# A change to a kernel

A Trainium2 kernel in raw Bass. Each change is traced through the code before it is run; then its result is given, and at the end why.

## The inputs

From the reference program:

~~~python
kernel_name = 'mk_hybrid_d1_jaxref_r4_fb9d23'
~~~

The reference program's inputs, by name, type and shape:

~~~text
L0_attn_a_u: float32 [2, 2048, 256]
L0_attn_a_A_diag: float32 [256]
L0_attn_a_Bmat: float32 [256, 256]
L0_attn_a_Cmat: float32 [256, 256]
L0_attn_a_Dmat: float32 [256, 256]
L0_attn_a_h0: float32 [256]
L0_attn_a_ln_gamma: float32 [256]
L0_attn_a_ln_beta: float32 [256]
L0_attn_b_w_kv_down: float32 [256, 128]
L0_attn_b_w_kv_up: float32 [128, 2048]
L0_attn_b_w_q: float32 [256, 1024]
L0_attn_b_w_out: float32 [1024, 256]
L0_ffn_W_r: float32 [256, 256]
L0_ffn_W_k: float32 [256, 256]
L0_ffn_W_v: float32 [256, 256]
L0_ffn_mu_r: float32 [256]
L0_ffn_mu_k: float32 [256]
~~~

## The kernel

This version passes the check below. Parts that the changes do not touch are left out, as marked.

~~~python
from contextlib import ExitStack
import concourse.bass as bass
from concourse import mybir
ALU = mybir.AluOpType
ACT = mybir.ActivationFunctionType
AX = mybir.AxisListType
F32 = mybir.dt.float32
F32R = mybir.dt.float32r
BF16 = mybir.dt.bfloat16
P = 128
NB, T, C = 2, 2048, 256
CH = C // P
BLK = 512
NBLK = T // BLK
TPB = BLK // P
NT = T // P
NBL = NB * NBLK
NH, DH = 16, 64
NPAIR = NH // 2
RANK = 128
EPS = 1e-5
CLAMP = 1e6
MASKED = -3.0e38
WQKV = 2 * P + P + P
WPC = WQKV + C
NPROB = 4
NQ = 4
NKS, NVS = 7, 6
LEAD = 20
NDEN, QUAD = 8, 32
NG = 3
DVE_OUT = 62
MIX = [(1, 0), (1, 1), (0, 0), (0, 1)]
UNITS = [(b, p, j) for b in range(NB) for p in range(NPAIR) for j in range(NBLK)]
NU = len(UNITS)
STATS_BEFORE = {(0, 1, 0): 1, (1, 2, 0): 0}
class Waits:
    def __init__(self, engine):
        self.engine, self.seen = engine, {}
    def wait_ge(self, sem, value):
        if value > self.seen.get(sem.name, 0):
            self.seen[sem.name] = value
            self.engine.wait_ge(sem, value)
def terms(a, b):
    return [(a[0], b[0]), (a[0], b[1]), (a[1], b[0])]
class Plan:
    def __init__(self):
        self.tasks, self.bank = [], {}
        self.normal, self.stats, self.roots, self.acc = {}, {}, {}, {}
        self.n_normal = self.n_stats = self.n_roots = self.n_acc = self.step = self.turn = 0
        self.count = [0] * 8
        self.in_steps, self.done, self.chores = False, set(), []
        self.kinds, self.nth, self.masked = {}, {}, {}
        self.start, self.step_of = [], {}
        for idx in range(NU):
            self.start.append(len(self.step_of))
            for t in range(TPB * (UNITS[idx][2] + 1)):
                self.step_of[idx, t] = len(self.step_of)
        self.freed = [None] * 8
        self.phases()
    def take(self, task, *groups):
        entries = []
        for g in groups:
            free = [self.freed[b] for b in g if self.freed[b]]
            self.count[g[0]] += 1
            mark = (g[0], self.count[g[0]])
            for b in g:
                self.freed[b] = mark
            entries.append((g, free, mark))
        self.bank[task] = entries
    def any_bank(self, n):
        out = [((self.turn + i) % 8,) for i in range(n)]
        self.turn += n
        return out
    def one_bank(self):
        if self.in_steps:
            return (7,)
        self.turn += 1
        return ((7, 0, 1, 2, 3)[self.turn % 5],)
    def add(self, *task):
        kind = task[0]
        self.tasks.append(task)
        self.normal[task] = self.n_normal
        self.kinds[kind] = self.kinds.get(kind, 0) + 1
        self.nth[task] = self.kinds[kind]
        if kind in ("ssm_normal", "turn_normal"):
            self.n_normal += TPB
        elif kind in ("ssm_front", "turn"):
            self.take(task, *([(7,)] * CH if self.in_steps else self.any_bank(CH)))
        elif kind in ("tail_norm", "att_normal"):
            self.n_normal += 2
        elif kind in ("ssm_states", "ssm_output", "update"):
            self.take(task, *self.any_bank(2))
        elif kind == "products":
            self.take(task, *self.any_bank(4))
        elif kind in ("x_stats", "g_stats"):
            self.stats[task] = self.n_stats
            self.n_stats += 1
        elif kind == "inverse_std":
            self.n_roots += 1
            self.roots[task] = self.n_roots
        elif kind in ("query", "key", "value", "turn_max", "latent", "denominators", "turn_tiles", "project"):
            self.take(task, self.one_bank())
        elif kind == "maximum":
            self.take(task, (5, 6))
        elif kind == "score":
            n = 2 * (self.step_of[task[1:]] % 2)
            if task[2] >= TPB * UNITS[task[1]][2]:
                self.masked[task[1:]] = len(self.masked) + 1
            self.take(task, (n,), (n + 1,))
        elif kind == "accumulate":
            _, idx, t = task
            x0 = P * max(0, t - TPB * UNITS[idx][2])
            if t:
                self.n_acc += 2 if t == 1 and x0 else 1
            self.acc[idx, t] = self.n_acc
    def seq_stats(self, b, parts):
        out = []
        for i in range(parts):
            piece = [("x_stats", "seq", b, k) for k in range(b * NT + i * NT // parts, b * NT + (i + 1) * NT // parts)]
            if i == parts - 1:
                piece.append(("inverse_std", "seq", b, b * NT, (b + 1) * NT))
            out.append(piece)
        return out
    def add_all(self, tasks):
        for task in tasks:
            self.add(*task)
    def phases(self):
        self.first_layers()
        self.attention()
    def mixer_stats(self, b, version, parts):
        return [[(*t, version) for t in piece] for piece in self.seq_stats(b, parts)]
    def first_layers(self):
        def stats(*blocks):
            for k in range(blocks[0] * TPB, (blocks[-1] + 1) * TPB):
                self.add("x_stats", "ssm", 0, k, 0)
            self.add("inverse_std", "ssm", blocks[0], blocks[0] * TPB, (blocks[-1] + 1) * TPB, 0)
# ... lines 138 to 142 left out
        self.add("ssm_normal", 1)
        self.add("ssm_front", 1)
        self.add("mixer_weights", "a")
        for k in range(NBL + 4):
            tail, mixed, updated = k - 1, k - 2, k - 3
            if k < NBL:
                self.add("ssm_states", k)
            if 0 <= mixed < NBL:
                self.add("turn_normal", "a", mixed)
            if 0 <= updated < NBL:
                self.add("update", "a", updated)
            if 0 <= mixed < NBL:
                self.add("turn", "a", mixed)
                self.add("mix_tokens", "a", mixed)
            if 0 <= tail < NBL:
                self.add("tail_norm", tail * TPB)
                self.add("tail_norm", tail * TPB + 2)
            if k == 0:
                stats(*range(NBLK, NBL))
            if k + 2 < NBL:
                self.add("ssm_normal", k + 2)
# ... lines 164 to 170 left out
            if 0 <= mixed < NBL:
                self.add("products", "a", mixed)
                self.add("square", "a", mixed)
            for n in range(tail * TPB, (tail + 1) * TPB):
                if 0 <= tail < NBL:
                    self.add("x_stats", "seq", tail // NBLK, n, 1)
            for n in range(k * TPB, (k + 1) * TPB):
# ... lines 178 to 185 left out
                self.add("inverse_std", "seq", 0, 0, NT, 2)
                self.add("latent_weights")
                self.need("att_normal", 0, 0)
            if k == NBL:
                for t in range(0, NT // 2, 2):
                    self.need("turn_tiles", 0, t)
            if k == NBL + 1:
                for t in range(NT // 2, NT, 2):
                    self.need("turn_tiles", 0, t)
                self.need("latent", 0, 0)
                self.need("latent", 0, 1)
            if k == NBL + 2:
                self.need("latent", 0, 2)
                self.need("latent", 0, 3)
    def last_mixer(self):
        for i in range(NBL + 1):
            piece = [] if i else [("mixer_start",)]
            if 1 < i + 1 < NBL:
                piece.append(("mix_tokens", "b", i + 1))
            if i < NBL:
                piece += [("products", "b", i), ("square", "b", i)]
            yield piece
            piece = []
            for a, z in [(NBLK, NBL - 1)] if i == 0 else [(NBL - 1, NBL)] if i == 4 else []:
                piece += [("x_stats", "seq", 1, k, 3) for k in range(a * TPB, z * TPB)]
                piece.append(("inverse_std", "seq", 1, a * TPB, z * TPB, 3))
            if i + 2 < NBL:
                piece.append(("turn", "b", i + 2))
            if i + 3 < NBL:
                piece.append(("turn_normal", "b", i + 3))
            if i:
                piece.append(("update", "b", i - 1))
            yield piece
    def need(self, *task):
        if task in self.done:
            return
        self.done.add(task)
        kind = task[0]
        if kind == "turn_tiles":
            _, b, t = task
            if b:
                self.need("query", self.unit_of(b - 1, NPAIR - 1, t // TPB))
            self.need("att_normal", b, t)
        elif kind == "latent":
            _, b, j = task
            if b:
                self.need("key", self.unit_of(b - 1, NPAIR - 1, j))
                self.need("value", self.unit_of(b - 1, NPAIR - 1, j))
            for t in range(j * TPB, (j + 1) * TPB, 2):
                self.need("turn_tiles", b, t)
        elif kind in ("query", "key", "value"):
            b, p, j = UNITS[task[1]]
            self.need("latent", b, j)
            self.need("load_pair", b * NPAIR + p)
            while chores := [x for x in self.chores if x[0] == "pair_lo"]:
                self.chore(chores[0])
            if kind == "query" and task[1] >= NQ:
                assert ("score", task[1] - NQ, TPB * (UNITS[task[1] - NQ][2] + 1) - 1) in self.done
        elif kind == "maximum":
            _, idx, c, t = task
            self.need("query", idx)
            self.need("key", idx - UNITS[idx][2] + c)
        elif kind == "load_pair" and task[1] >= 2:
            assert all((k, (task[1] - 1) * NBLK - 1) in self.done for k in ("query", "key", "value"))
        elif kind == "load_out" and task[1] >= 2:
            assert ("project", (task[1] - 1) * NBLK - 1, 1) in self.done
        elif kind == "project":
            assert ("load_out", UNITS[task[1]][0] * NPAIR + UNITS[task[1]][1]) in self.done
        elif kind == "minus_max" and task[1]:
            self.need("turn_max", task[1] - 1)
        elif kind == "turn_max":
            idx = task[1]
            assert ("minus_max", idx) in self.done
        elif kind == "score":
            self.need("turn_max", task[1])
        elif kind == "take_out" and task[1] >= 2:
            assert ("two_parts", task[1] - 2) in self.done
        elif kind == "two_parts" and task[1]:
            assert ("project", task[1] - 1, 1) in self.done
        elif kind == "weigh":
            _, idx, t = task
            self.need("value", idx - UNITS[idx][2] + t // TPB)
        self.add(*task)
        if kind == "turn_tiles" and task[2] + 2 < NT:
            self.need("att_normal", task[1], task[2] + 2)
        if kind == "load_pair":
            self.chores += [("pair_lo", task[1], i) for i in range(2)]
    def chore(self, task):
        self.chores.remove(task)
        self.need(*task)
    @staticmethod
    def unit_of(b, p, j):
        return (b * NPAIR + p) * NBLK + j
    def fillers(self):
        out, start = [], self.start
        for idx, (b, p, j) in enumerate(UNITS):
            n, first, at = b * NPAIR + p, idx - j, start[idx]
            early = 8 if p == NPAIR - 1 else 0
            if p == 0:
                for t in range(j * TPB, (j + 1) * TPB, 2):
                    out.append((at - LEAD - 18, at - LEAD - 7, ("turn_tiles", b, t)))
                out.append((at - LEAD - 16, at - LEAD - 6, ("latent", b, j)))
            out.append((max(start[idx - 3] if idx >= NQ else -99, at - LEAD - 8), at - LEAD - 2, ("query", idx)))
            out.append((max(start[first] + 4 if j == 3 else start[first] - LEAD - 8, at + TPB * j - LEAD - 10 - early), at + TPB * j - LEAD - 4, ("key", idx)))
            out.append((max(start[first] + 4 if j >= 2 else start[first] - LEAD - 8, at + TPB * j - 14 - early), at + TPB * j - 3 - early, ("value", idx)))
        return sorted(out, key=lambda x: x[:2])
    def attention(self):
        self.add("attention_start")
        for kind in ("key", "query", "value"):
            self.need(kind, 0)
        steps = list(self.step_of)
        maxima = [(idx, c, t) for idx, (_, _, j) in enumerate(UNITS) for c in range(j + 1) for t in range(TPB)]
        fillers, side, at, s = self.fillers(), [], 0, -2
        later = []
        ahead = {-14: [("channel_start", "b"), ("mixer_weights", "b"), ("turn_normal", "b", 0)],
                 -12: [("turn", "b", 0), ("turn_normal", "b", 1)], -10: [("turn", "b", 1), ("mix_tokens", "b", 0)],
                 -6: [("mix_tokens", "b", 1)], -4: [("turn_normal", "b", 2)]}
        loads = [(start_of - LEAD - 14, ("load_pair", n)) for n, start_of in enumerate(self.start[::NBLK])]
        loads += [(start_of - 10, ("load_out", n)) for n, start_of in enumerate(self.start[::NBLK])]
        def maximum():
            nonlocal at
            idx, c, t = maxima[at]
            self.need("maximum", idx, c, t)
            at += 1
            if (c, t) == (UNITS[idx][2], TPB - 1):
                self.need("minus_max", idx)
                fillers.append((s + 2, self.start[idx] - 4, ("turn_max", idx)))
            chore()
        def chore():
            if self.chores:
                self.chore(self.chores[0])
        def filler(latest):
            open_ = sorted((x for x in fillers if x[0] <= s and x[2] not in self.done), key=lambda x: x[1])
            if open_ and open_[0][1] <= latest:
                fillers.remove(open_[0])
                self.need(*open_[0][2])
        def output(idx):
            later.extend([(s + 2, ("denominators", idx)), (s + 6, ("invert", idx)), (s + 8, ("scale_out", idx)), (s + 10, ("two_parts", idx))])
        def due(kind):
            ready = [x for x in later if x[1][0] == kind and x[0] <= s]
            if not ready or kind == "two_parts" and ready[0][1][1] and ("project", ready[0][1][1] - 1, 1) not in self.done:
                return False
            later.remove(ready[0])
            self.need(*ready[0][1])
            if kind == "two_parts":
                fillers.extend([(s + 2, s + 4 + half, ("project", ready[0][1][1], half)) for half in range(2)])
            return True
        for n in range(TPB):
            maximum()
        self.need("key", 1)
        self.need("query", 1)
        self.need("turn_max", 0)
        self.in_steps = True
        for s in range(0, len(steps) + 2, 2):
            for load in sorted(x for x in loads if x[0] <= s):
                loads.remove(load)
                self.need(*load[1])
            for b in [STATS_BEFORE[UNITS[i]] for i in range(NU) if s == self.start[i] and UNITS[i] in STATS_BEFORE]:
                side += self.mixer_stats(b, 2 if b else 3, NT)
            urgent = max([self.start[i] + TPB * (UNITS[i][2] + 1) for i in range(NU) if self.start[i] <= s + 4])
            goal = min(len(maxima), max(urgent, min(s + 2 + LEAD, at + 3)))
            if at < goal:
                maximum()
            for step in steps[s:s + 2]:
                self.need("score", *step)
            diagonal = any(t >= TPB * UNITS[idx][2] for idx, t in steps[s:s + 2])
            if diagonal:
                filler(10 ** 6)
            if at < goal:
                maximum()
            else:
                chore()
            due("invert")
            if not diagonal:
                filler(10 ** 6)
            while at < goal - 1:
                maximum()
            for idx, t in steps[max(0, s - 2):s]:
                self.need("weigh", idx, t)
                self.need("accumulate", idx, t)
                if t == TPB * (UNITS[idx][2] + 1) - 1:
                    self.need("take_out", idx)
                    output(idx)
            if at < goal:
                maximum()
            due("two_parts")
            due("scale_out")
# ... lines 373 to 384 left out
            for _ in range(4):
                filler(10 ** 6)
            fillers = [x for x in fillers if x[2] not in self.done]
        assert at == len(maxima) and not side and not later and not fillers
def build(nc, u, wA, wF, wKD, wPair, aDiag, h0, gb, mu, out):
    plan = Plan()
    rden_rows = nc.dram_tensor("rden_rows", (2, BLK), F32).ap()
    tasks, step_of = plan.tasks, plan.step_of
    with ExitStack() as ctx:
        def sb(where, name, shape, dt=F32):
            return where.enter_context(nc.sbuf_tensor(name, shape, dt))
        def sem(name):
            return ctx.enter_context(nc.semaphore(name))
        scores = ctx.enter_context(nc.psum_tensor("scores", [P, 4, BLK], F32))
        heads_out = ctx.enter_context(nc.psum_tensor("heads_out", [P, BLK], F32))
        two_heads = ctx.enter_context(nc.psum_tensor("two_heads", [P, 2, BLK], F32))
        beside = ctx.enter_context(nc.psum_tensor("beside", [P, BLK], F32))
        banks = [scores[:, i, :] for i in range(4)] + [heads_out[:, :]] + [two_heads[:, i, :] for i in range(2)] + [beside[:, :]]
        filled = [sem(f"filled{i}") for i in range(8)]
        emptied = [sem(f"emptied{i}") for i in range(8)]
        def bank(task, i=0):
            return banks[plan.bank[task][i][0][0]]
        def free(task, i=0):
            return [(emptied[b], n) for b, n in plan.bank[task][i][1]]
        def full(task, i=0):
            b, n = plan.bank[task][i][2]
            return filled[b], n
        def empty(task, i=0):
            b, n = plan.bank[task][i][2]
            return emptied[b], n
# ... lines 415 to 417 left out
        ident_zero, ident_ok, att_fill, att_const, masked = (
            sem(s) for s in ("ident_zero", "ident_ok", "att_fill", "att_const", "masked"))
# ... lines 420 to 423 left out
        act_gamma, act_beta, not_nan, no_nan, nan_to_num, x_plus_ssm = (
            sem(s) for s in ("act_gamma", "act_beta", "not_nan", "no_nan", "nan_to_num", "x_plus_ssm"))
        mu_ok = sem("mu_ok")
        ffn = {w: {s: sem(f"{s}_{w}") for s in ("edge", "mix_old", "mix", "relu", "kact", "x_plus_ffn")}
               for w in "ab"}
# ... lines 429 to 434 left out
        X = sb(ctx, "X", [P, NB * NT, C])
# ... lines 436 to 441 left out
        def channel_weights(where, w):
            return {"w": sb(where, f"wF{w}", [P, 3, CH, C]), "mu": sb(where, f"mu{w}", [P, 2, CH]),
                    "one_mu": sb(where, f"one_mu{w}", [P, 2, CH])}
        def channel_memory(where, w):
            return {"xn": sb(where, f"xnF{w}", [P, 2, TPB, C]), "xT": sb(where, f"xTF{w}", [P, 2, CH, BLK + 1]),
                    "mix": sb(where, f"mix{w}", [P, 2, 2, CH, BLK]), "kact": sb(where, f"kact{w}", [P, 2, CH, BLK]),
                    "gate": sb(where, f"gate{w}", [P, 2, TPB, C])}
        M = {}
# ... lines 450 to 457 left out
        wP_raw = sb(early, "wP_raw", [P, WPC])
        kd_raw = wP_raw[:, 0:CH * RANK].rearrange("p (c r) -> p c r", c=CH)
        with ExitStack() as tail_scope:
            gamma_beta = sb(tail_scope, "gamma_beta", [P, 2, C])
            G = sb(tail_scope, "G", [P, NG * TPB, C])
            nrm = sb(tail_scope, "nrm", [P, 2, 2, C])
            clp = sb(tail_scope, "clp", [P, 2, 2, C])
            msk = sb(tail_scope, "msk", [P, 2, C])
            fin = sb(tail_scope, "fin", [P, 2, 2, C], mybir.dt.uint32)
            wgt = {"a": channel_weights(tail_scope, "a")}
            wA_sb = sb(tail_scope, "wA_sb", [P, 3, CH, C])
            a_in = sb(tail_scope, "a_in", [P, CH])
            a_abs = sb(tail_scope, "a_abs", [P, CH])
# ... lines 471 to 474 left out
            xn = sb(tail_scope, "xn", [P, 2, TPB, C])
            xT = sb(tail_scope, "xT", [P, 3, CH, BLK])
            xs = sb(tail_scope, "xs", [P, 2, CH, BLK])
            M["a"] = channel_memory(tail_scope, "a")
        with ExitStack() as ph:
            mask = sb(ph, "mask", [P, BLK])
            part_max = sb(ph, "part_max", [P, TPB, 2, NBLK])
            row_max = sb(ph, "row_max", [P, TPB, 2, DH])
            wP_hi = [sb(ph, f"wP_hi{i}", [P, WPC], F32R) for i in range(2)]
            wP_lo = [sb(ph, f"wP_lo{i}", [P, WPC], F32R) for i in range(2)]
            q_hi = [sb(ph, f"q_hi{i}", [P, BLK], F32R) for i in range(NQ)]
            q_lo = [sb(ph, f"q_lo{i}", [P, BLK], F32R) for i in range(NQ)]
            neg_max = [sb(ph, f"neg_max{i}", [P, BLK], F32R) for i in range(NQ)]
            k_hi = [sb(ph, f"k_hi{i}", [P, BLK], F32R) for i in range(NKS)]
            k_lo = [sb(ph, f"k_lo{i}", [P, BLK], F32R) for i in range(NKS)]
            V = [sb(ph, f"V{i}", [P, TPB, P]) for i in range(NVS)]
            prob = [sb(ph, f"prob{i}", [P, 2, BLK]) for i in range(NPROB)]
            acc = [sb(ph, f"acc{i}", [P, 2, BLK]) for i in range(2)]
            ones = sb(ph, "ones", [P, QUAD])
            sel = sb(ph, "sel", [P, P], F32R)
            limit = sb(ph, "limit", [P, P])
            den_rows = sb(ph, "den_rows", [P, BLK // 2])
            den = sb(ph, "den", [2 * NDEN, BLK // NDEN])
            inverse = sb(ph, "inverse", [2 * NDEN, BLK // NDEN])
            rden = sb(ph, "rden", [P, BLK])
            oT = [sb(ph, f"oT{i}", [P, BLK]) for i in range(2)]
            oT_hi = sb(ph, "oT_hi", [P, BLK], F32R)
            oT_lo = sb(ph, "oT_lo", [P, BLK], F32R)
        early.close()
        with ExitStack() as ph:
            M["b"] = channel_memory(ph, "b")
            wgt["b"] = channel_weights(ph, "b")
        def wp(n, a, z):
            return wP_hi[n % 2][:, a:z], wP_lo[n % 2][:, a:z]
        def unit(idx):
            b, p, j = UNITS[idx]
            return b, b * NPAIR + p, j
        def head(h):
            return slice(h * DH, (h + 1) * DH)
        def last_step(idx):
            return idx, TPB * (UNITS[idx][2] + 1) - 1
        def last_of_pair(idx):
            return last_step(idx // NBLK * NBLK + NBLK - 1)
        def seq_roots(b, version):
            return plan.roots["inverse_std", "seq", b, b * NT, (b + 1) * NT, version]
        def ssm_roots(i):
            a, z = (0, 1) if i == 0 else (1, NBLK) if i < NBLK else (NBLK, NBL)
            return plan.roots["inverse_std", "ssm", a, a * TPB, z * TPB, 0]
        def round_roots(k):
            return plan.roots["inverse_std", "round", k, max(0, k - 1) * TPB, min(k + 1, NBL) * TPB, 0]
        def turn_roots(f, i):
            if f == "a":
                return round_roots(i + 1)
            if i < NBLK:
                return seq_roots(0, 3)
            a, z = (NBLK, NBL - 1) if i < NBL - 1 else (NBL - 1, NBL)
            return plan.roots["inverse_std", "seq", 1, a * TPB, z * TPB, 3]
        def attention_read(b):
            return plan.normal["att_normal", b, NT - 2] + 2
        def attention_memory(w):
            for kind in ("query", "key", "value", "turn_max"):
                w.wait_ge(*full((kind, NU - 1)))
            w.wait_ge(wO_ok, NB * NPAIR)
        def tensor_program(pe):
            w = Waits(pe)
            def product(dst, pairs, first=True, last=True):
                for n, (l, r) in enumerate(pairs):
                    made = pe.matmul(dst, l, r, start=first and n == 0, stop=last and n == len(pairs) - 1)
                return made
            def transposed(task, normal, xn_of):
                for h in range(CH):
                    for s, v in free(task, h):
                        w.wait_ge(s, v)
                    for t in range(TPB):
                        w.wait_ge(normalised, plan.normal[normal] + t + 1)
                        w.wait_ge(ident_ok, 1)
                        made = pe.transpose(bank(task, h)[:, t * P:(t + 1) * P], xn_of(t)[:, h * P:(h + 1) * P], ident[:, :])
                    made.then_inc(full(task, h)[0], 1)
            for task in tasks:
# ... lines 554 to 605 left out
                elif kind == "update":
                    _, f, i = task
                    wt, kact = wgt[f]["w"], M[f]["kact"][:, i % 2]
                    w.wait_ge(ffn[f]["kact"], 2 * i + 2)
                    for t0 in range(0, TPB, 2):
                        for s, v in free(task, t0 // 2):
# ... lines 612 to 614 left out
                            pairs = [(kact[:, c, cols], wt[:, 2, c, :]) for c in range(CH)]
                            made = product(bank(task, t0 // 2)[:, q * C:(q + 1) * C], pairs)
                        made.then_inc(full(task, t0 // 2)[0], 1)
                elif kind == "attention_start":
                    w.wait_ge(ffn["a"]["x_plus_ffn"], 2 * NBL)
                elif kind == "turn_tiles":
                    _, b, t = task
                    for s, v in free(task):
                        w.wait_ge(s, v)
                    w.wait_ge(normalised, plan.normal["att_normal", b, t] + 2)
                    for h in range(CH):
                        for q in range(2):
# ... lines 627 to 634 left out
                        w.wait_ge(*empty(("turn_tiles", b, t)))
# ... lines 636 to 647 left out
                        w.wait_ge(*empty(("turn_tiles", b, t)))
# ... lines 649 to 689 left out
                elif kind == "score":
# ... lines 691 to 707 left out
                    for h in range(2):
                        pe.matmul(bank(task, h)[:, x0:], sel[head(h), :], neg_max[i][head(h), x0:], start=False, stop=True).then_inc(full(task, h)[0], 1)
                elif kind == "weigh":
                    _, idx, t = task
# ... lines 712 to 714 left out
                    for h in range(2):
                        w.wait_ge(*empty(("score", idx, t), h))
                    w.wait_ge(*empty(("value", idx - j + c)))
                    if t == 0:
                        w.wait_ge(oT_raw_ok, idx)
                    for h in range(2):
                        made = pe.matmul(heads_out[head(h), x0:], V[(idx - j + c) % NVS][:, tt, head(h)], prob[step % NPROB][:, h, x0:],
                                         start=t == 0, stop=t == TPB * (j + 1) - 1)
                    made.then_inc(weighed, 1)
                elif kind == "denominators":
                    idx = task[1]
                    for s, v in free(task):
                        w.wait_ge(s, v)
                    w.wait_ge(acc_ok, plan.acc[last_step(idx)])
                    for h in range(2):
                        for e in range(2):
# ... lines 731 to 744 left out
        def vector_program(ve):
            w = Waits(ve)
            def split(hi, lo, raw, hi_sem, lo_sem, n):
                ve.tensor_copy(hi, raw).then_inc(hi_sem, 1)
                w.wait_ge(hi_sem, n)
                ve.tensor_tensor(lo, raw, hi, ALU.subtract).then_inc(lo_sem, 1)
            def tile_stats(task, k, src):
                n = plan.stats[task]
                w.wait_ge(bn_aggr, n - 3)
                w.wait_ge(minus_mean_ok, n_roots)
                if task[0] == "x_stats" and task[-1] == 3:
                    w.wait_ge(normalised, attention_read(task[2]))
                ve.bn_stats(stats[:, n % 4, :], src).then_inc(bn_stats, 1)
                w.wait_ge(bn_stats, n + 1)
                ve.bn_aggr(mean_var[:, k, :], stats[:, n % 4, :]).then_inc(bn_aggr, 1)
            n_stats = n_roots = 0
            for task in tasks:
# ... lines 762 to 850 left out
                elif kind == "update":
                    _, f, i = task
                    s_, m_, done = i % 2, M[f], ffn[f]
                    for t0 in range(0, TPB, 2):
                        w.wait_ge(*full(task, t0 // 2))
                        w.wait_ge(*empty(("products", f, i), CH + t0 // 2))
                        ve.tensor_tensor(m_["gate"][:, s_, t0:t0 + 2, :], bank(task, t0 // 2).rearrange("p (t c) -> p t c", c=C),
                                         m_["gate"][:, s_, t0:t0 + 2, :], ALU.mult).then_inc(empty(task, t0 // 2)[0], 1)
                elif kind == "attention_start":
                    w.wait_ge(ffn["a"]["x_plus_ffn"], 2 * NBL)
                elif kind == "latent_weights":
                    w.wait_ge(kd_in, 16)
                    split(kd_hi[:, :, :], kd_lo[:, :, :], kd_raw[:, :, :], kd_hi_ok, kd_ok, 1)
                elif kind == "pair_lo":
                    _, n, i = task
                    cols = slice(i * 2 * P, (i + 1) * 2 * P)
                    w.wait_ge(wP_hi_ok, n + 1)
                    ve.tensor_tensor(wP_lo[n % 2][:, cols], wP_raw[:, cols], wP_hi[n % 2][:, cols], ALU.subtract).then_inc(wP_ok, 1)
                elif kind == "load_out":
                    n = task[1]
                    w.wait_ge(wO_hi_ok, n + 1)
                    ve.tensor_tensor(wP_lo[n % 2][:, WQKV:], wP_raw[:, WQKV:], wP_hi[n % 2][:, WQKV:], ALU.subtract).then_inc(wO_ok, 1)
                elif kind == "turn_tiles":
                    _, b, t = task
# ... lines 875 to 947 left out
        def scalar_program(ac):
            w = Waits(ac)
            def normalise(dst, src, k):
                return ac.activation(dst, src, ACT.Identity, bias=minus_mean[:, k:k + 1], scale=rstd[:, k:k + 1])
            for task in tasks:
# ... lines 953 to 1018 left out
                elif kind == "products":
# ... lines 1020 to 1025 left out
                    for t0 in range(0, TPB, 2):
                        k = CH + t0 // 2
                        w.wait_ge(*full(task, k))
                        w.wait_ge(ffn[f]["x_plus_ffn"], 2 * (i - 1))
                        ac.activation(M[f]["gate"][:, i % 2, t0:t0 + 2, :], bank(task, k).rearrange("p (t c) -> p t c", c=C),
                                      ACT.Sigmoid).then_inc(empty(task, k)[0], 1)
                elif kind == "square":
                    _, f, i = task
                    for m in range(CH):
                        w.wait_ge(*empty(("products", f, i), m))
                        ac.activation(M[f]["kact"][:, i % 2, m, :], M[f]["kact"][:, i % 2, m, :], ACT.Square).then_inc(ffn[f]["kact"], 1)
                elif kind == "attention_start":
                    w.wait_ge(ffn["a"]["x_plus_ffn"], 2 * NBL)
                elif kind == "load_pair":
                    n = task[1]
                    w.wait_ge(wP_in, 16 * (n + 1))
                    if n >= 2:
                        for made in ("query", "key", "value"):
                            w.wait_ge(*full((made, (n - 1) * NBLK - 1)))
                    ac.activation(wP_hi[n % 2][:, 0:WQKV], wP_raw[:, 0:WQKV], ACT.Copy).then_inc(wP_hi_ok, 1)
                elif kind == "load_out":
                    n = task[1]
                    w.wait_ge(wP_in, 16 * (n + 1))
                    if n >= 2:
                        w.wait_ge(*full(("project", (n - 1) * NBLK - 1, 1)))
                    ac.activation(wP_hi[n % 2][:, WQKV:], wP_raw[:, WQKV:], ACT.Copy).then_inc(wO_hi_ok, 1)
                elif kind == "att_normal":
                    _, b, t = task
                    w.wait_ge(minus_mean_ok, seq_roots(b, 2))
                    if t >= 4:
                        w.wait_ge(*full(("turn_tiles", b, t - 4)))
                    elif b:
                        w.wait_ge(*full(("turn_tiles", b - 1, NT - 4 + t)))
                    for k in (t, t + 1):
                        normalise(axn[k % 4][:, :], X[:, b * NT + k, :], b * NT + k).then_inc(normalised, 1)
                elif kind == "turn_tiles":
# ... lines 1062 to 1128 left out
        def gpsimd_program(po):
# ... lines 1130 to 1134 left out
            for task in tasks:
# ... lines 1136 to 1145 left out
                elif kind == "tail_add":
                    k = task[1]
                    m = k // 2
                    w.wait_ge(nan_to_num, m + 1)
                    po.tensor_tensor(X[:, k:k + 2, :], X[:, k:k + 2, :], clp[:, m % 2, :, :], ALU.add).then_inc(x_plus_ssm, 1)
                elif kind == "update":
                    _, f, i = task
                    for t0 in range(0, TPB, 2):
                        k = i * TPB + t0
                        w.wait_ge(*empty(task, t0 // 2))
                        po.tensor_tensor(X[:, k:k + 2, :], X[:, k:k + 2, :], M[f]["gate"][:, i % 2, t0:t0 + 2, :], ALU.add).then_inc(ffn[f]["x_plus_ffn"], 1)
                elif kind == "attention_start":
                    w.wait_ge(ffn["a"]["x_plus_ffn"], 2 * NBL)
                    po.memset(mask[:, :], 0.0).then_inc(att_fill, 1)
                    w.wait_ge(att_fill, 1)
                    po.affine_select(out=mask[:, :], in_=mask[:, :], compare_op=ALU.is_ge, fill=MASKED, base=BLK - P,
                                     pattern=[[-1, BLK]], channel_multiplier=1).then_inc(att_const, 1)
                    po.memset(limit[:, :], -MASKED).then_inc(att_fill, 1)
                    w.wait_ge(att_fill, 2)
                    po.affine_select(out=limit[:, :], in_=limit[:, :], compare_op=ALU.is_ge, fill=MASKED, base=0,
                                     pattern=[[1, P]], channel_multiplier=-1).then_inc(att_const, 1)
                    po.memset(ones[:, :], 1.0).then_inc(att_fill, 1)
                    po.memset(sel[:, :].bitcast(F32), 0.0).then_inc(att_fill, 1)
                    po.memset(row_max[:, :, 0, :], 0.0).then_inc(att_fill, 1)
                    po.memset(row_max[:, :, 1, :], 0.0).then_inc(att_fill, 1)
                    w.wait_ge(att_fill, 6)
                    for h in range(2):
                        po.memset(sel[h * DH:h * DH + 1, :].bitcast(F32), 1.0).then_inc(att_const, 1)
                elif kind == "accumulate":
                    _, idx, t = task
                    if t == 0:
                        continue
# ... lines 1178 to 1201 left out
        def sync_program(sp):
            w = Waits(sp)
            def load_x(i):
                sp.dma_start(X[:, i * TPB:(i + 1) * TPB, :],
                             u[i * BLK:(i + 1) * BLK, :].rearrange("(t p) c -> p t c", p=P)).then_inc(x_in[i], 16)
# ... lines 1207 to 1212 left out
            for i in range(2, NBL):
                load_x(i)
            sp.dma_start(wgt["a"]["mu"][:, :, :], mu).then_inc(mu_in, 16)
            sp.dma_start(wgt["a"]["w"][:, :, :, :], wF).then_inc(wF_in, 16)
            sp.dma_start(kd_raw[:, :, :], wKD).then_inc(kd_in, 16)
            for task in tasks:
                kind = task[0]
                if kind == "latent_weights":
                    w.wait_ge(kd_ok, 1)
                    sp.dma_start(wP_raw[:, :], wPair[0]).then_inc(wP_in, 16)
                elif kind == "denominators":
                    idx = task[1]
                    w.wait_ge(*empty(task))
                    w.wait_ge(inverted, idx)
                    sp.dma_start(den[:, :], den_rows[0:P:QUAD, :]).then_inc(den_spread, 16)
                elif kind == "invert":
                    idx = task[1]
# ... lines 1230 to 1256 left out
def kernel(L0_attn_a_u, L0_attn_a_A_diag, L0_attn_a_Bmat, L0_attn_a_Cmat, L0_attn_a_Dmat, L0_attn_a_h0,
# ... lines 1258 to 1262 left out
    def halves(w):
        return np.asarray(w).reshape(CH, P, -1).transpose(1, 0, 2)
    def cols(v):
        return np.asarray(v).reshape(CH, P).T
    wq, up, wo = np.asarray(L0_attn_b_w_q), np.asarray(L0_attn_b_w_kv_up), np.asarray(L0_attn_b_w_out)
    HD = NH * DH
# ... lines 1269 to 1283 left out
    args = [nc.dram_tensor(k, v.shape, mybir.dt.from_np(v.dtype), kind="ExternalInput").ap() for k, v in arrays.items()]
    out = nc.dram_tensor("out", (NB * T, C), F32, kind="ExternalOutput").ap()
# ... lines 1286 to 1289 left out
~~~

## The check

Each version is built for the chip and then run in the instruction-level simulator with its race detector on. The run must end, and the outputs must be finite and agree with the reference within bounds. A version can fail by a data race, a semaphore race, a deadlock, NaN or inf, wrong values, a read of memory that it has not written, or a refusal by the build. The simulator fills memory that was never written with NaN and refuses most reads of bytes that still belong to an earlier tile. The race detector takes semaphore waits and drains, with what follows from them, as order. Queue order serves between TensorE's matmuls and transposes, except in the row-tile case below; on another engine it does not order a compute instruction's write after an earlier compute instruction's read, whatever the distance. It also counts as data races, when nothing orders them, two engines on one PSUM bank and 32-partition quadrant, reads included; two matmuls from different row tiles of one tiling mode into one bank and quadrant; and two Pool instructions in which different Q7 cores both read or both write the same 16 partitions, the cores being counted from each operand's start partition. A wait on an engine's compute instruction covers its earlier compute instructions. Most reads of SBUF or PSUM bytes last written under another tensor's name are refused, padding included.

## Change 1, to the kernel above

~~~diff
--- before.py
+++ after.py
@@ -31,6 +31,11 @@
 NG = 3
 DVE_OUT = 62
 MIX = [(1, 0), (1, 1), (0, 0), (0, 1)]
+ENTRY = {(8, "updated"): [("turn_tiles", 0, 0)], (8, "mixed"): [("turn_tiles", 0, 2)], (8, "tail"): [("latent", 0, 0)],
+         (8, "products"): [("turn_tiles", 0, 4)], (9, "begin"): [("attention_start",), ("load_pair", 0)],
+         (9, "updated"): [("key", 0), ("query", 0)], (9, "mixed"): ["maximum", ("turn_tiles", 0, 6), "maximum", ("value", 0)],
+         (9, "products"): ["maximum", ("latent", 0, 1), "maximum", ("turn_max", 0)], (9, "end"): [("key", 1), ("query", 1)],
+         (10, "updated"): ["maximum", ("turn_tiles", 0, 8), "maximum", "maximum"]}
 UNITS = [(b, p, j) for b in range(NB) for p in range(NPAIR) for j in range(NBLK)]
 NU = len(UNITS)
 STATS_BEFORE = {(0, 1, 0): 1, (1, 2, 0): 0}
@@ -51,7 +56,8 @@
         self.count = [0] * 8
         self.in_steps, self.done, self.chores = False, set(), []
         self.kinds, self.nth, self.masked = {}, {}, {}
-        self.start, self.step_of = [], {}
+        self.start, self.step_of, self.at = [], {}, 0
+        self.maxima = [(idx, c, t) for idx, (_, _, j) in enumerate(UNITS) for c in range(j + 1) for t in range(TPB)]
         for idx in range(NU):
             self.start.append(len(self.step_of))
             for t in range(TPB * (UNITS[idx][2] + 1)):
@@ -143,20 +149,24 @@
         self.add("ssm_normal", 1)
         self.add("ssm_front", 1)
         self.add("mixer_weights", "a")
-        for k in range(NBL + 4):
+        for k in range(NBL + 3):
             tail, mixed, updated = k - 1, k - 2, k - 3
+            self.entry(k, "begin")
             if k < NBL:
                 self.add("ssm_states", k)
             if 0 <= mixed < NBL:
                 self.add("turn_normal", "a", mixed)
             if 0 <= updated < NBL:
                 self.add("update", "a", updated)
+            self.entry(k, "updated")
             if 0 <= mixed < NBL:
                 self.add("turn", "a", mixed)
                 self.add("mix_tokens", "a", mixed)
+            self.entry(k, "mixed")
             if 0 <= tail < NBL:
                 self.add("tail_norm", tail * TPB)
                 self.add("tail_norm", tail * TPB + 2)
+            self.entry(k, "tail")
             if k == 0:
                 stats(*range(NBLK, NBL))
             if k + 2 < NBL:
@@ -171,6 +181,7 @@
             if 0 <= mixed < NBL:
                 self.add("products", "a", mixed)
                 self.add("square", "a", mixed)
+            self.entry(k, "products")
             for n in range(tail * TPB, (tail + 1) * TPB):
                 if 0 <= tail < NBL:
                     self.add("x_stats", "seq", tail // NBLK, n, 1)
@@ -186,17 +197,20 @@
                 self.add("inverse_std", "seq", 0, 0, NT, 2)
                 self.add("latent_weights")
                 self.need("att_normal", 0, 0)
-            if k == NBL:
-                for t in range(0, NT // 2, 2):
-                    self.need("turn_tiles", 0, t)
-            if k == NBL + 1:
-                for t in range(NT // 2, NT, 2):
-                    self.need("turn_tiles", 0, t)
-                self.need("latent", 0, 0)
-                self.need("latent", 0, 1)
-            if k == NBL + 2:
-                self.need("latent", 0, 2)
-                self.need("latent", 0, 3)
+            self.entry(k, "end")
+    def entry(self, k, place):
+        for task in ENTRY.get((k, place), []):
+            if task == "maximum":
+                self.next_maximum()
+            else:
+                self.need(*task)
+    def next_maximum(self):
+        idx, c, t = self.maxima[self.at]
+        self.need("maximum", idx, c, t)
+        self.at += 1
+        if (c, t) == (UNITS[idx][2], TPB - 1):
+            self.need("minus_max", idx)
+            return idx
     def last_mixer(self):
         for i in range(NBL + 1):
             piece = [] if i else [("mixer_start",)]
@@ -290,12 +304,9 @@
             out.append((max(start[first] + 4 if j >= 2 else start[first] - LEAD - 8, at + TPB * j - 14 - early), at + TPB * j - 3 - early, ("value", idx)))
         return sorted(out, key=lambda x: x[:2])
     def attention(self):
-        self.add("attention_start")
-        for kind in ("key", "query", "value"):
-            self.need(kind, 0)
+        self.heads_free = self.freed[4]
         steps = list(self.step_of)
-        maxima = [(idx, c, t) for idx, (_, _, j) in enumerate(UNITS) for c in range(j + 1) for t in range(TPB)]
-        fillers, side, at, s = self.fillers(), [], 0, -2
+        fillers, side, s = self.fillers(), [], -2
         later = []
         ahead = {-14: [("channel_start", "b"), ("mixer_weights", "b"), ("turn_normal", "b", 0)],
                  -12: [("turn", "b", 0), ("turn_normal", "b", 1)], -10: [("turn", "b", 1), ("mix_tokens", "b", 0)],
@@ -303,12 +314,8 @@
         loads = [(start_of - LEAD - 14, ("load_pair", n)) for n, start_of in enumerate(self.start[::NBLK])]
         loads += [(start_of - 10, ("load_out", n)) for n, start_of in enumerate(self.start[::NBLK])]
         def maximum():
-            nonlocal at
-            idx, c, t = maxima[at]
-            self.need("maximum", idx, c, t)
-            at += 1
-            if (c, t) == (UNITS[idx][2], TPB - 1):
-                self.need("minus_max", idx)
+            idx = self.next_maximum()
+            if idx is not None:
                 fillers.append((s + 2, self.start[idx] - 4, ("turn_max", idx)))
             chore()
         def chore():
@@ -330,11 +337,6 @@
             if kind == "two_parts":
                 fillers.extend([(s + 2, s + 4 + half, ("project", ready[0][1][1], half)) for half in range(2)])
             return True
-        for n in range(TPB):
-            maximum()
-        self.need("key", 1)
-        self.need("query", 1)
-        self.need("turn_max", 0)
         self.in_steps = True
         for s in range(0, len(steps) + 2, 2):
             for load in sorted(x for x in loads if x[0] <= s):
@@ -343,22 +345,20 @@
             for b in [STATS_BEFORE[UNITS[i]] for i in range(NU) if s == self.start[i] and UNITS[i] in STATS_BEFORE]:
                 side += self.mixer_stats(b, 2 if b else 3, NT)
             urgent = max([self.start[i] + TPB * (UNITS[i][2] + 1) for i in range(NU) if self.start[i] <= s + 4])
-            goal = min(len(maxima), max(urgent, min(s + 2 + LEAD, at + 3)))
-            if at < goal:
+            goal = min(len(self.maxima), max(urgent, min(s + 2 + LEAD, self.at + 3)))
+            if self.at < goal:
                 maximum()
+            due("invert")
             for step in steps[s:s + 2]:
                 self.need("score", *step)
-            diagonal = any(t >= TPB * UNITS[idx][2] for idx, t in steps[s:s + 2])
-            if diagonal:
-                filler(10 ** 6)
-            if at < goal:
+            if self.at < goal:
                 maximum()
             else:
                 chore()
-            due("invert")
-            if not diagonal:
-                filler(10 ** 6)
-            while at < goal - 1:
+            if s == 0:
+                self.add("first_layers_done")
+            filler(10 ** 6)
+            while self.at < goal - 1:
                 maximum()
             for idx, t in steps[max(0, s - 2):s]:
                 self.need("weigh", idx, t)
@@ -366,7 +366,7 @@
                 if t == TPB * (UNITS[idx][2] + 1) - 1:
                     self.need("take_out", idx)
                     output(idx)
-            if at < goal:
+            if self.at < goal:
                 maximum()
             due("two_parts")
             due("scale_out")
@@ -385,7 +385,7 @@
             for _ in range(4):
                 filler(10 ** 6)
             fillers = [x for x in fillers if x[2] not in self.done]
-        assert at == len(maxima) and not side and not later and not fillers
+        assert self.at == len(self.maxima) and not side and not later and not fillers
 def build(nc, u, wA, wF, wKD, wPair, aDiag, h0, gb, mu, out):
     plan = Plan()
     rden_rows = nc.dram_tensor("rden_rows", (2, BLK), F32).ap()
@@ -458,13 +458,14 @@
         wP_raw = sb(early, "wP_raw", [P, WPC])
         kd_raw = wP_raw[:, 0:CH * RANK].rearrange("p (c r) -> p c r", c=CH)
         with ExitStack() as tail_scope:
+            wgt = {"a": channel_weights(tail_scope, "a")}
+            M["a"] = channel_memory(tail_scope, "a")
             gamma_beta = sb(tail_scope, "gamma_beta", [P, 2, C])
             G = sb(tail_scope, "G", [P, NG * TPB, C])
             nrm = sb(tail_scope, "nrm", [P, 2, 2, C])
             clp = sb(tail_scope, "clp", [P, 2, 2, C])
             msk = sb(tail_scope, "msk", [P, 2, C])
             fin = sb(tail_scope, "fin", [P, 2, 2, C], mybir.dt.uint32)
-            wgt = {"a": channel_weights(tail_scope, "a")}
             wA_sb = sb(tail_scope, "wA_sb", [P, 3, CH, C])
             a_in = sb(tail_scope, "a_in", [P, CH])
             a_abs = sb(tail_scope, "a_abs", [P, CH])
@@ -475,31 +476,35 @@
             xn = sb(tail_scope, "xn", [P, 2, TPB, C])
             xT = sb(tail_scope, "xT", [P, 3, CH, BLK])
             xs = sb(tail_scope, "xs", [P, 2, CH, BLK])
-            M["a"] = channel_memory(tail_scope, "a")
         with ExitStack() as ph:
+            def slots(name, a, z, shape, dt=F32):
+                return [sb(ph, f"{name}{i}", shape, dt) for i in range(a, z)]
+            k_hi, k_lo = slots("k_hi", 2, NKS, [P, BLK], F32R), slots("k_lo", 2, NKS, [P, BLK], F32R)
+            q_hi, q_lo = slots("q_hi", 2, NQ, [P, BLK], F32R), slots("q_lo", 2, NQ, [P, BLK], F32R)
+            neg_max = slots("neg_max", 2, NQ, [P, BLK], F32R)
+            V = slots("V", 2, NVS, [P, TPB, P])
+            wP_hi, wP_lo = slots("wP_hi", 1, 2, [P, WPC], F32R), slots("wP_lo", 1, 2, [P, WPC], F32R)
+            acc = slots("acc", 1, 2, [P, 2, BLK])
+            den_rows = sb(ph, "den_rows", [P, BLK // 2])
+            rden = sb(ph, "rden", [P, BLK])
+            oT_hi = sb(ph, "oT_hi", [P, BLK], F32R)
+            oT_lo = sb(ph, "oT_lo", [P, BLK], F32R)
             mask = sb(ph, "mask", [P, BLK])
             part_max = sb(ph, "part_max", [P, TPB, 2, NBLK])
             row_max = sb(ph, "row_max", [P, TPB, 2, DH])
-            wP_hi = [sb(ph, f"wP_hi{i}", [P, WPC], F32R) for i in range(2)]
-            wP_lo = [sb(ph, f"wP_lo{i}", [P, WPC], F32R) for i in range(2)]
-            q_hi = [sb(ph, f"q_hi{i}", [P, BLK], F32R) for i in range(NQ)]
-            q_lo = [sb(ph, f"q_lo{i}", [P, BLK], F32R) for i in range(NQ)]
-            neg_max = [sb(ph, f"neg_max{i}", [P, BLK], F32R) for i in range(NQ)]
-            k_hi = [sb(ph, f"k_hi{i}", [P, BLK], F32R) for i in range(NKS)]
-            k_lo = [sb(ph, f"k_lo{i}", [P, BLK], F32R) for i in range(NKS)]
-            V = [sb(ph, f"V{i}", [P, TPB, P]) for i in range(NVS)]
-            prob = [sb(ph, f"prob{i}", [P, 2, BLK]) for i in range(NPROB)]
-            acc = [sb(ph, f"acc{i}", [P, 2, BLK]) for i in range(2)]
+            k_hi, k_lo = slots("k_hi", 0, 2, [P, BLK], F32R) + k_hi, slots("k_lo", 0, 2, [P, BLK], F32R) + k_lo
+            q_hi, q_lo = slots("q_hi", 0, 2, [P, BLK], F32R) + q_hi, slots("q_lo", 0, 2, [P, BLK], F32R) + q_lo
+            neg_max = slots("neg_max", 0, 2, [P, BLK], F32R) + neg_max
+            V = slots("V", 0, 2, [P, TPB, P]) + V
+            wP_hi, wP_lo = slots("wP_hi", 0, 1, [P, WPC], F32R) + wP_hi, slots("wP_lo", 0, 1, [P, WPC], F32R) + wP_lo
+            acc = slots("acc", 0, 1, [P, 2, BLK]) + acc
+            prob = slots("prob", 0, NPROB, [P, 2, BLK])
             ones = sb(ph, "ones", [P, QUAD])
             sel = sb(ph, "sel", [P, P], F32R)
             limit = sb(ph, "limit", [P, P])
-            den_rows = sb(ph, "den_rows", [P, BLK // 2])
             den = sb(ph, "den", [2 * NDEN, BLK // NDEN])
             inverse = sb(ph, "inverse", [2 * NDEN, BLK // NDEN])
-            rden = sb(ph, "rden", [P, BLK])
-            oT = [sb(ph, f"oT{i}", [P, BLK]) for i in range(2)]
-            oT_hi = sb(ph, "oT_hi", [P, BLK], F32R)
-            oT_lo = sb(ph, "oT_lo", [P, BLK], F32R)
+            oT = slots("oT", 0, 2, [P, BLK])
         early.close()
         with ExitStack() as ph:
             M["b"] = channel_memory(ph, "b")
@@ -531,6 +536,9 @@
             return plan.roots["inverse_std", "seq", 1, a * TPB, z * TPB, 3]
         def attention_read(b):
             return plan.normal["att_normal", b, NT - 2] + 2
+        def state_space_memory(w):
+            w.wait_ge(*full(("ssm_output", NBL - 1), 1))
+            w.wait_ge(x_plus_ssm, 2 * NBL)
         def attention_memory(w):
             for kind in ("query", "key", "value", "turn_max"):
                 w.wait_ge(*full((kind, NU - 1)))
@@ -615,8 +623,6 @@
                             pairs = [(kact[:, c, cols], wt[:, 2, c, :]) for c in range(CH)]
                             made = product(bank(task, t0 // 2)[:, q * C:(q + 1) * C], pairs)
                         made.then_inc(full(task, t0 // 2)[0], 1)
-                elif kind == "attention_start":
-                    w.wait_ge(ffn["a"]["x_plus_ffn"], 2 * NBL)
                 elif kind == "turn_tiles":
                     _, b, t = task
                     for s, v in free(task):
@@ -717,6 +723,8 @@
                     w.wait_ge(*empty(("value", idx - j + c)))
                     if t == 0:
                         w.wait_ge(oT_raw_ok, idx)
+                    if t == idx == 0:
+                        w.wait_ge(emptied[plan.heads_free[0]], plan.heads_free[1])
                     for h in range(2):
                         made = pe.matmul(heads_out[head(h), x0:], V[(idx - j + c) % NVS][:, tt, head(h)], prob[step % NPROB][:, h, x0:],
                                          start=t == 0, stop=t == TPB * (j + 1) - 1)
@@ -857,6 +865,8 @@
                         ve.tensor_tensor(m_["gate"][:, s_, t0:t0 + 2, :], bank(task, t0 // 2).rearrange("p (t c) -> p t c", c=C),
                                          m_["gate"][:, s_, t0:t0 + 2, :], ALU.mult).then_inc(empty(task, t0 // 2)[0], 1)
                 elif kind == "attention_start":
+                    state_space_memory(w)
+                elif kind == "first_layers_done":
                     w.wait_ge(ffn["a"]["x_plus_ffn"], 2 * NBL)
                 elif kind == "latent_weights":
                     w.wait_ge(kd_in, 16)
@@ -1035,6 +1045,8 @@
                         w.wait_ge(*empty(("products", f, i), m))
                         ac.activation(M[f]["kact"][:, i % 2, m, :], M[f]["kact"][:, i % 2, m, :], ACT.Square).then_inc(ffn[f]["kact"], 1)
                 elif kind == "attention_start":
+                    state_space_memory(w)
+                elif kind == "first_layers_done":
                     w.wait_ge(ffn["a"]["x_plus_ffn"], 2 * NBL)
                 elif kind == "load_pair":
                     n = task[1]
@@ -1155,7 +1167,7 @@
                         w.wait_ge(*empty(task, t0 // 2))
                         po.tensor_tensor(X[:, k:k + 2, :], X[:, k:k + 2, :], M[f]["gate"][:, i % 2, t0:t0 + 2, :], ALU.add).then_inc(ffn[f]["x_plus_ffn"], 1)
                 elif kind == "attention_start":
-                    w.wait_ge(ffn["a"]["x_plus_ffn"], 2 * NBL)
+                    state_space_memory(w)
                     po.memset(mask[:, :], 0.0).then_inc(att_fill, 1)
                     w.wait_ge(att_fill, 1)
                     po.affine_select(out=mask[:, :], in_=mask[:, :], compare_op=ALU.is_ge, fill=MASKED, base=BLK - P,
@@ -1171,6 +1183,9 @@
                     w.wait_ge(att_fill, 6)
                     for h in range(2):
                         po.memset(sel[h * DH:h * DH + 1, :].bitcast(F32), 1.0).then_inc(att_const, 1)
+                    w.wait_ge(att_const, 4)
+                elif kind == "first_layers_done":
+                    w.wait_ge(ffn["a"]["x_plus_ffn"], 2 * NBL)
                 elif kind == "accumulate":
                     _, idx, t = task
                     if t == 0:
@@ -1217,7 +1232,9 @@
             sp.dma_start(kd_raw[:, :, :], wKD).then_inc(kd_in, 16)
             for task in tasks:
                 kind = task[0]
-                if kind == "latent_weights":
+                if kind == "first_layers_done":
+                    w.wait_ge(ffn["a"]["x_plus_ffn"], 2 * NBL)
+                elif kind == "latent_weights":
                     w.wait_ge(kd_ok, 1)
                     sp.dma_start(wP_raw[:, :], wPair[0]).then_inc(wP_in, 16)
                 elif kind == "denominators":
~~~

### Trace

1. The diff, hunk by hunk.
- `ENTRY`: attention tasks placed in first-layer rounds 8 to 10.
- `__init__`: `maxima` and `at` become Plan fields.
- First-layer loop: `range(NBL + 4)` becomes `range(NBL + 3)`, with `entry` calls; the old blocks for k = 8, 9, 10 go.
- `next_maximum`: shared by `entry` and the closure `maximum`.
- `attention`: prologue removed, `heads_free = self.freed[4]`, `due("invert")` ahead of the scores, one filler after the maximum, `first_layers_done` at s = 0.
- SBUF: `wgt["a"]` and `M["a"]` first in `tail_scope`; slots reordered in `ph`.
- `state_space_memory`: waits on `ssm_output` 7 and `x_plus_ssm` 16.
- PE: `attention_start` wait removed, bank 4 wait at the first weigh.
- DVE, ACT, Pool: the lighter wait at `attention_start`, the `x_plus_ffn` wait at `first_layers_done`; Pool also waits `att_const` 4; SP gains the `x_plus_ffn` wait.

2. Planner, entry order. Round 8 does turn_tiles 0 and 2, then latent 0, whose `need` asks for turn_tiles 0 and 2: present. Round 9 begins with `attention_start` and `load_pair` 0. `key` 0 drains both `pair_lo` chores through the `while chores` line. Maxima 0 to 3 follow, so `minus_max` 0 exists before `turn_max` 0, as its assert requires. `latent` 1 needs turn_tiles 4 and 6, placed at (8, products) and (9, mixed). `key` 1 and `query` 1 end round 9. Round 10 takes maxima 4 to 6 of unit 1 against key 0. `at` is then 7.

3. Is att_normal for batch 0 ready before (8, updated)? `inverse_std seq 0 0 NT 2` and the prefetch `self.need("att_normal", 0, 0)` are printed, but their condition on k is left out. In the old loop the k = 8 block directly below asked for turn_tiles 0, which itself pulls att_normal 0, so the prefetch only has a use in an earlier round. Batch 0 finishes with update 3, at k = 6, so round 7 can hold it. This remains an inference.

4. Dropped round k = 11: updated = 8, mixed = 9, tail = 10, all outside `range(NBL)`. The printed lines add nothing there.

5. Step s = 0. `urgent` = 4 + 8 = 12 and goal = 12. Maximum 7 runs (key 0), scores (0,0) and (0,1), maximum 8 (key 1, done), then `first_layers_done`. Maxima 9 to 11 and `minus_max` 1 follow it. `load_out` 0 comes before it and writes the 0 slots `wP_hi[0]` and `wP_lo[0]`. `load_pair` 1 is due at 40 − 34 = 6, after it.

6. Which slots are written before `first_layers_done`? k 0 and 1, q 0 and 1, `neg_max[0]`, `V[0]`, `wP[0]`, `prob[0]` and `prob[1]`, mask, part_max, row_max and Pool's constants. Does any of these lie on channel memory "a", still in use? Channel "a": 6144 + 16 + 16 + 8192 + 8208 + 16384 + 8192 + 8192 = 55344 bytes. The leading `ph` buffers: k 2..6 hi and lo 20480, q and neg_max 12288 (32768), V 2..5 8192 (40960), wP slot 1 6144 (47104), acc 1 4096 (51200), den_rows 1024, rden 2048, oT_hi and oT_lo 4096, giving 58368. `mask` starts about 3000 bytes past channel "a", and both scopes start right after `wP_raw`. The early writes miss it.

7. The early writes do land on `G` through `xs`. Their last uses: PE reads of xn, xT, xs and wA_sb end with `ssm_output` 7; nrm, clp, msk and fin feed `tail_add`. There m runs 0 to 15, one increment of `x_plus_ssm` each, so 16 = 2·NBL is the last. PE's wait covers its earlier instructions, and waits carry what they follow from. Uses of the buffers in lines 471 to 474 are left out.

8. Can `attention_start` at round 9 deadlock? `turn_normal` 7 follows it in round 9 and needs block 7 with its SSM sum; tail 7 is round 8. So both waited events belong to earlier tasks. Pool's updates 6 and 7 come later and are not waited on there. ACT's gate in products 7 waits `x_plus_ffn` 12, that is updates 0 to 5, the last in round 8. `first_layers_done` follows update 7 (round 10) in every queue.

9. Leading slots: key, query or value 2 and later, acc 1, den_rows, rden and oT parts come after `first_layers_done` on DVE, ACT, Pool and SP. PE writes only PSUM, so it needs no such wait for SBUF.

10. The removed PE wait had also protected PSUM. Scores, maxima, keys, denominators and projections take banks through `take` and its `free` list. `heads_out`, bank 4, is not taken by weigh. Before the steps only `any_bank` can give bank 4, so `freed[4]` is (4, n), and `w.wait_ge(emptied[plan.heads_free[0]], plan.heads_free[1])` precedes the first weigh. Maxima mark banks 5 and 6 with (5, n), and a later `any_bank` task on bank 6 then waits `emptied[5]`. That agrees.

11. Pool neighbours. The last constant write is `sel[64:65]`, done by core 0 on partitions 64 to 79, since cores count from the operand's start. The next Pool work is now update 6, where core 4 writes those partitions. The Trainium skill's GPSIMD page says consecutive Pool instructions are no barrier between cores. Increments of `att_const`: two affine_selects and two memsets, 4 in all; `w.wait_ge(att_const, 4)` orders them.

12. Reordering `ph` also changes what `M["b"]` may overlay. `M["b"]` and its weights need 55344 bytes from the base of `early`, whose other contents are left out. Formerly any spill past `wP_raw` hit mask and row_max; now it would hit `k_hi2`. Is that slot live when the "b" mixer starts, 14 steps before the end? Unit 63 uses keys 60 to 63, slots 4, 5, 6, 0. Slots 2 and 3 were last keys 58 and 59, read through unit 59. `attention_memory` waits on query 63 being full, and `need` asserts that score 59's last step was placed before query 63; PE matmuls complete in order. So a spill of up to 4096 bytes is ordered. A larger spill would reach slot 4; its size cannot be formed from printed lines. An estimate from full-length token and latent halves (32768 + 16384 + 2048 + 3072 = 54272, plus tiles) gives a spill of about 1 KiB or none.

13. Steps order: `due("invert")` now runs before the scores of the same s; denominators are due at +2 and invert at +6, so denominators stay first. Fillers with negative deadlines (turn_tiles 10 to 14, latents 2 and 3, `query` 2, `key` 2) sort first, and `need` pulls anything missing. `turn_max` 0 needs no filler, having been done in round 9.

14. Total space: the same tensors in another order, so no growth beyond padding.

15. Weighing: no fault is certain. The riskiest access is the early writing of attention buffers while channel "a" is live, closed by 58368 against 55344 bytes and by `state_space_memory`. The residual doubts are the unseen size of `early` and the round of `inverse_std` version 2. The forecast is that the version passes.

Verdict before the run: it passes the check (chance of passing: 77 in 100).

### Result

The version passed the check. It also gave the right result on a Trainium2 chip.

## Why change 1 passed

A near version failed with a data race:

~~~text
RaceCondition: Serialization hazard (Pool instruction with Q7 core 0 writing SBUF partitions 64-79 then Pool instruction with Q7 core 4 writing SBUF partitions 64-79): the earlier instruction is Pool instruction #77 and engine Pool is only synchronized with Pool instructions through #75 when the current instruction issues; two Q7 cores both reading, or both writing, the same 16 SBUF partitions at the same time can corrupt data and hang the Pool engine (seen on trn2 hardware). Make the Pool engine wait for the earlier instruction's completion before it issues the current one.
Earlier instruction:
[cut]
~~~

From that version to this one:

~~~diff
--- before.py
+++ after.py
@@ -1184,4 +1184,5 @@
                     for h in range(2):
                         po.memset(sel[h * DH:h * DH + 1, :].bitcast(F32), 1.0).then_inc(att_const, 1)
+                    w.wait_ge(att_const, 4)
                 elif kind == "first_layers_done":
                     w.wait_ge(ffn["a"]["x_plus_ffn"], 2 * NBL)
~~~

The narrowest place is Pool's queue. `attention_start` now sits in round 9, before `("update", "a", 6)` and 7, so Pool runs the `X` additions directly behind the constant memsets. The second memset, on `sel[h * DH:h * DH + 1, :]` with h = 1, starts at partition 64, so Q7 core 0 writes partitions 64-79. The following `po.tensor_tensor(X[:, k:k + 2, :], ...)` starts at partition 0, so core 4 writes those partitions. The Trainium skill's GPSIMD page says consecutive Pool instructions are no barrier between the cores.

`w.wait_ge(att_const, 4)` closes it: two affine_selects and two memsets make four increments. The near version lacks only that line, and its message names core 0, then core 4, on partitions 64-79, with Pool synchronized only through #75 when #77 is the earlier write. The message gives no operands; the `sel` memset followed by an update is the likely pair. The rule comes from the message, with the page behind it.

The other large risk, early attention writes over live channel "a" memory, is closed by layout: 55344 bytes of "a" lie under 58368 bytes of late-used slots, and `state_space_memory` covers the rest.

The trace in hindsight. Step 11 decided it: it names the two cores, the partitions, the count of four and the wait. Steps 6 and 10 close the layout and bank 4 by printed lines; step 7's account of the last uses rests partly on lines left out.

Step 3 rested on the left-out condition around `inverse_std` version 2; the pass settles that the build's order works. Step 12 rested on the unseen contents of `early` and on an estimate; the pass shows no refused or racing overlay in the simulator, though the size of the spill stays unknown. Step 7 left lines 471 to 474 unseen, and the pass found no race there.

To carry over. When Pool work is moved so that a write starting at a nonzero partition is followed by one starting at partition 0, count the Q7 cores from each operand's start and look for a completion wait between the two.
